# Issue condition of the per-chunk residual-row and modulation-row loads on the sync queue

A Trainium2 kernel in raw Bass, reviewed for correctness before it was run.

## The reference

~~~python
import numpy as np
import jax
import jax.numpy as jnp
def _softmax(x, axis=-1):
    return jax.nn.softmax(x, axis=axis)
def _gelu(x):
    return jax.nn.gelu(x, approximate=True)
def _silu(x):
    return jax.nn.silu(x)
def _sigmoid(x):
    return jax.nn.sigmoid(x)
def _layernorm(x, axis=-1, eps=1e-05):
    m = jnp.mean(x, axis=axis, keepdims=True)
    v = jnp.var(x, axis=axis, keepdims=True)
    return (x - m) / jnp.sqrt(v + eps)
def _scatter_add(tgt, idx, src, axis=0):
    return tgt.at[idx].add(src)
def _segment_sum(src, seg, n):
    return jax.ops.segment_sum(src, seg, n)
kernel_name = 'mk_cond_resid_d2_seqx_r4_96a3a3'
def setup_inputs(seed: int=0):
    np.random.seed(seed)
    _w = jnp.asarray
    def _rec_inputs():
        import jax
        import jax.numpy as jnp
        _rk = jax.random.key(seed)
        x = -0.0002928 + 1 * jax.random.normal(jax.random.fold_in(_rk, 1), (32, 64, 256), jnp.float32)
        _lenS = 64 - jax.random.randint(jax.random.fold_in(_rk, 7), (32,), 0, max(1, 64 // 4) + 1, jnp.int32)
        _lenS2 = 64 - jax.random.randint(jax.random.fold_in(_rk, 8), (32,), 0, max(1, 64 // 4) + 1, jnp.int32)
        cond_256 = -0.106481 + 1.03144 * jax.random.normal(jax.random.fold_in(_rk, 12), (32, 64), jnp.float32)
        _validS = jnp.arange(64)[None, :] < _lenS[:, None]
        _validS2 = jnp.arange(64)[None, :] < _lenS2[:, None]
        _causal = jnp.tril(jnp.ones((64, 64), dtype=bool))
        mask_SxS_bk1 = jnp.broadcast_to(_validS[0:1, :], (64, 64))
        return (x, cond_256, mask_SxS_bk1)
    x, cond_256, mask_SxS_bk1 = _rec_inputs()
    def _L0_cond_setup():
        import jax, jax.numpy as jnp
        import numpy as np
        EPS = 1e-06
        key = jax.random.key(seed)
        ks = jax.random.split(key, 8)
        B, S, E, C = (2, 512, 256, 64)
        x = jax.random.normal(ks[0], (B, S, E), dtype=jnp.float32)
        mask = jnp.triu(jnp.ones((S, S), dtype=bool), k=1)
        conditioning = jax.random.normal(ks[1], (B, C), dtype=jnp.float32)
        sc = 1.0 / np.sqrt(E)
        Wq = jax.random.normal(ks[2], (E, E), dtype=jnp.float32) * sc
        Wk = jax.random.normal(ks[3], (E, E), dtype=jnp.float32) * sc
        Wv = jax.random.normal(ks[4], (E, E), dtype=jnp.float32) * sc
        Wo = jax.random.normal(ks[5], (E, E), dtype=jnp.float32) * sc
        rms_scale = jnp.ones((E,), dtype=jnp.float32)
        Wc = jax.random.normal(ks[6], (2 * E, C), dtype=jnp.float32) * 0.02
        bc = jax.random.normal(ks[7], (2 * E,), dtype=jnp.float32) * 0.02
        return {'x': x, 'mask': mask, 'conditioning': conditioning, 'Wq': Wq, 'Wk': Wk, 'Wv': Wv, 'Wo': Wo, 'rms_scale': rms_scale, 'Wc': Wc, 'bc': bc}
    _L0_cond_all = _L0_cond_setup()
    _L0_cond_in = {k: v for k, v in _L0_cond_all.items() if k in ('Wq', 'Wk', 'Wv', 'Wo', 'rms_scale', 'Wc', 'bc')}
    del _L0_cond_all
    def _L1_cond_setup():
        import jax, jax.numpy as jnp
        import numpy as np
        D_MODEL = 256
        D_T = 64
        N_HEADS = 16
        HIDDEN = 4 * D_MODEL
        EPS = 1e-06
        def _tc_rmsnorm(x, t, gw, gb, bw, bb):
            g = (t @ gw.T + gb)[:, None, :]
            b = (t @ bw.T + bb)[:, None, :]
            inv_rms = jax.lax.rsqrt(jnp.mean(x * x, axis=-1, keepdims=True) + EPS)
            return g * x * inv_rms + b
        def _attention(x, Wq, Wk, Wv, Wo):
            B, L, D = x.shape
            H = N_HEADS
            dh = D // H
            scale = np.sqrt(dh).astype(np.float32)
            q = (x @ Wq.T).reshape(B, L, H, dh)
            k = (x @ Wk.T).reshape(B, L, H, dh)
            v = (x @ Wv.T).reshape(B, L, H, dh)
            attn = jnp.einsum('blhd,bmhd->bhlm', q, k) / scale
            p = jax.nn.softmax(attn, axis=-1)
            o = jnp.einsum('bhlm,bmhd->blhd', p, v).reshape(B, L, D)
            return o @ Wo.T
        def _swiglu(x, gate_w, hid_w, out_w):
            return jax.nn.silu(x @ gate_w.T) * (x @ hid_w.T) @ out_w.T
        key = jax.random.key(seed)
        ks = jax.random.split(key, 20)
        B, L = (8, 256)
        s_d = 1.0 / np.sqrt(D_MODEL)
        s_t = 1.0 / np.sqrt(D_T)
        s_h = 1.0 / np.sqrt(HIDDEN)
        return {'x': jax.random.normal(ks[0], (B, L, D_MODEL), jnp.float32), 't': jax.random.normal(ks[1], (B, D_T), jnp.float32), 'Wq': jax.random.normal(ks[2], (D_MODEL, D_MODEL), jnp.float32) * s_d, 'Wk': jax.random.normal(ks[3], (D_MODEL, D_MODEL), jnp.float32) * s_d, 'Wv': jax.random.normal(ks[4], (D_MODEL, D_MODEL), jnp.float32) * s_d, 'Wo': jax.random.normal(ks[5], (D_MODEL, D_MODEL), jnp.float32) * s_d, 'g1w': jax.random.normal(ks[6], (D_MODEL, D_T), jnp.float32) * s_t, 'g1b': jnp.ones((D_MODEL,), jnp.float32), 'b1w': jax.random.normal(ks[7], (D_MODEL, D_T), jnp.float32) * s_t, 'b1b': jnp.zeros((D_MODEL,), jnp.float32), 'g2w': jax.random.normal(ks[8], (D_MODEL, D_T), jnp.float32) * s_t, 'g2b': jnp.ones((D_MODEL,), jnp.float32), 'b2w': jax.random.normal(ks[9], (D_MODEL, D_T), jnp.float32) * s_t, 'b2b': jnp.zeros((D_MODEL,), jnp.float32), 'gate_w': jax.random.normal(ks[10], (HIDDEN, D_MODEL), jnp.float32) * s_d, 'hid_w': jax.random.normal(ks[11], (HIDDEN, D_MODEL), jnp.float32) * s_d, 'out_w': jax.random.normal(ks[12], (D_MODEL, HIDDEN), jnp.float32) * s_h}
    _L1_cond_all = _L1_cond_setup()
    _L1_cond_in = {k: v for k, v in _L1_cond_all.items() if k in ('Wq', 'Wk', 'Wv', 'Wo', 'g1w', 'g1b', 'b1w', 'b1b', 'g2w', 'g2b', 'b2w', 'b2b', 'gate_w', 'hid_w', 'out_w')}
    del _L1_cond_all
    return {'x': x, 'cond_256': cond_256, 'mask_SxS_bk1': mask_SxS_bk1, 'L0_cond_Wq': _L0_cond_in['Wq'], 'L0_cond_Wk': _L0_cond_in['Wk'], 'L0_cond_Wv': _L0_cond_in['Wv'], 'L0_cond_Wo': _L0_cond_in['Wo'], 'L0_cond_rms_scale': _L0_cond_in['rms_scale'], 'L0_cond_Wc': _L0_cond_in['Wc'], 'L0_cond_bc': _L0_cond_in['bc'], 'L1_cond_Wq': _L1_cond_in['Wq'], 'L1_cond_Wk': _L1_cond_in['Wk'], 'L1_cond_Wv': _L1_cond_in['Wv'], 'L1_cond_Wo': _L1_cond_in['Wo'], 'L1_cond_g1w': _L1_cond_in['g1w'], 'L1_cond_g1b': _L1_cond_in['g1b'], 'L1_cond_b1w': _L1_cond_in['b1w'], 'L1_cond_b1b': _L1_cond_in['b1b'], 'L1_cond_g2w': _L1_cond_in['g2w'], 'L1_cond_g2b': _L1_cond_in['g2b'], 'L1_cond_b2w': _L1_cond_in['b2w'], 'L1_cond_b2b': _L1_cond_in['b2b'], 'L1_cond_gate_w': _L1_cond_in['gate_w'], 'L1_cond_hid_w': _L1_cond_in['hid_w'], 'L1_cond_out_w': _L1_cond_in['out_w']}
def reference(x, cond_256, mask_SxS_bk1, L0_cond_Wq, L0_cond_Wk, L0_cond_Wv, L0_cond_Wo, L0_cond_rms_scale, L0_cond_Wc, L0_cond_bc, L1_cond_Wq, L1_cond_Wk, L1_cond_Wv, L1_cond_Wo, L1_cond_g1w, L1_cond_g1b, L1_cond_b1w, L1_cond_b1b, L1_cond_g2w, L1_cond_g2b, L1_cond_b2w, L1_cond_b2b, L1_cond_gate_w, L1_cond_hid_w, L1_cond_out_w):
    import jax
    import jax.numpy as jnp
    def _L0_cond_ref(x, mask, conditioning, Wq, Wk, Wv, Wo, rms_scale, Wc, bc):
        import jax, jax.numpy as jnp
        import numpy as np
        EPS = 1e-06
        B, S, E = x.shape
        H = 16
        D = E // H
        scale = D ** (-0.5)
        def proj(W):
            return (x @ W.T).reshape(B, S, H, D).transpose(0, 2, 1, 3)
        q, k, v = (proj(Wq), proj(Wk), proj(Wv))
        scores = jnp.einsum('bhsd,bhtd->bhst', q, k) * scale
        scores = jnp.where(mask[None, None, :, :], -jnp.inf, scores)
        attn = jax.nn.softmax(scores, axis=-1)
        out = jnp.einsum('bhst,bhtd->bhsd', attn, v)
        out = out.transpose(0, 2, 1, 3).reshape(B, S, E)
        out = out @ Wo.T
        rms = jnp.sqrt(jnp.mean(out * out, axis=-1, keepdims=True) + EPS)
        xn = out / rms * rms_scale
        mod = jax.nn.silu(conditioning) @ Wc.T + bc
        shift, sc = jnp.split(mod, 2, axis=-1)
        xn = xn * (1.0 + sc[:, None, :]) + shift[:, None, :]
        return xn
    def _L1_cond_ref(x, t, Wq, Wk, Wv, Wo, g1w, g1b, b1w, b1b, g2w, g2b, b2w, b2b, gate_w, hid_w, out_w):
        import jax, jax.numpy as jnp
        import numpy as np
        D_MODEL = 256
        D_T = 64
        N_HEADS = 16
        HIDDEN = 4 * D_MODEL
        EPS = 1e-06
        def _tc_rmsnorm(x, t, gw, gb, bw, bb):
            g = (t @ gw.T + gb)[:, None, :]
            b = (t @ bw.T + bb)[:, None, :]
            inv_rms = jax.lax.rsqrt(jnp.mean(x * x, axis=-1, keepdims=True) + EPS)
            return g * x * inv_rms + b
        def _attention(x, Wq, Wk, Wv, Wo):
            B, L, D = x.shape
            H = N_HEADS
            dh = D // H
            scale = np.sqrt(dh).astype(np.float32)
            q = (x @ Wq.T).reshape(B, L, H, dh)
            k = (x @ Wk.T).reshape(B, L, H, dh)
            v = (x @ Wv.T).reshape(B, L, H, dh)
            attn = jnp.einsum('blhd,bmhd->bhlm', q, k) / scale
            p = jax.nn.softmax(attn, axis=-1)
            o = jnp.einsum('bhlm,bmhd->blhd', p, v).reshape(B, L, D)
            return o @ Wo.T
        def _swiglu(x, gate_w, hid_w, out_w):
            return jax.nn.silu(x @ gate_w.T) * (x @ hid_w.T) @ out_w.T
        x = x + _attention(_tc_rmsnorm(x, t, g1w, g1b, b1w, b1b), Wq, Wk, Wv, Wo)
        return x + _swiglu(_tc_rmsnorm(x, t, g2w, g2b, b2w, b2b), gate_w, hid_w, out_w)
    x = x + _L0_cond_ref(x, mask_SxS_bk1, cond_256, L0_cond_Wq, L0_cond_Wk, L0_cond_Wv, L0_cond_Wo, L0_cond_rms_scale, L0_cond_Wc, L0_cond_bc)
    x = x + _L1_cond_ref(x, cond_256, L1_cond_Wq, L1_cond_Wk, L1_cond_Wv, L1_cond_Wo, L1_cond_g1w, L1_cond_g1b, L1_cond_b1w, L1_cond_b1b, L1_cond_g2w, L1_cond_g2b, L1_cond_b2w, L1_cond_b2b, L1_cond_gate_w, L1_cond_hid_w, L1_cond_out_w)
    return x
_drawn_inputs = setup_inputs
def setup_inputs(seed=0):
    import zlib
    import numpy as np
    out = dict(_drawn_inputs(seed))
    spreads = {'L0_cond_rms_scale': (1.0, 0.2),
     'L1_cond_g1b': (1.0, 0.2),
     'L1_cond_b1b': (0.0, 0.1),
     'L1_cond_g2b': (1.0, 0.2),
     'L1_cond_b2b': (0.0, 0.1)}
    factors = {'L0_cond_bc': 2.69}
    for name, (base, spread) in spreads.items():
        noise = np.random.default_rng([zlib.crc32(name.encode()), seed]).standard_normal(out[name].shape)
        drawn = base * np.exp(spread * noise) if base else spread * noise
        out[name] = jnp.asarray(drawn.astype(out[name].dtype))
    for name, factor in factors.items():
        out[name] = (out[name] * factor).astype(out[name].dtype)
    return out
~~~

## The kernel before

This version passed the check below.

Parts that the change does not touch are left out, as marked.

~~~python
from contextlib import ExitStack
import concourse.bass as bass
from concourse import mybir
ALU = mybir.AluOpType
ACT = mybir.ActivationFunctionType
AX = mybir.AxisListType
F32 = mybir.dt.float32
F32R = mybir.dt.float32r
U8 = mybir.dt.uint8
P = 128
NB, S, D = 32, 64, 256
H, DH = 16, 16
DT = 64
HID = 1024
KT = D // P
NP = H // 2
DE = DH + 1
NT = 2
TC = NT * P
NCH = NB * S // TC
CB = TC // S
NR = 4
NJ = HID // P
EPS = 1e-6
SCALE = DH ** -0.5
BIG = 1e30
WBLK = 512
WCOL = {w: WBLK * n for n, w in enumerate(["k0", "q0", "v0", "o0", "k1", "q1", "v1", "o1"])}
WCOL["gate"], WCOL["hid"], WCOL["out"] = 4096, 4096 + 2 * HID, 4096 + 4 * HID
NWB = (4096 + 6 * HID) // WBLK
W_ORDER = [
# ... lines 32 to 34 left out
W_BLOCK = {
# ... lines 36 to 39 left out
LO_DVE, HI_POOL, NSTAGE = 8, 8, 5
CHAINS = [
# ... lines 42 to 44 left out
NCHAIN = len(CHAINS)
CHAIN_OF = {x: a for a, x in enumerate(CHAINS)}
K_BANK = [0, 3, 1, 7, 6, 0, 3, 6, 7, 2, 7, 7, 7, 5, 3, 2]
Q_BANK = [1, 0, 2, 4, 3, 7, 6, 7, 4, 3, 2, 2, 0, 4, 4, 0]
V_BANK = [2, 1, 3, 3, 0, 2, 3, 6, 7, 7, 3, 7, 7, 0, 5, 2]
OT_BANK = [7, 3, 5, 6, 4, 7, 3, 1, 5, 7, 5, 3, 3, 4, 1, 2]
Y_BANK = [3, 6, 7, 3, 0, 7, 7, 3, 6, 1, 2, 3, 3, 2, 3, 2]
XT_BANK = [4, 3, 1, 6, 4, 2, 3, 5, 6, 7, 4, 2, 3, 4, 2, 0]
S_BANK = [
    [3, 4, 5, 6], [0, 4, 5, 6], [0, 1, 2, 7], [0, 1, 2, 7], [2, 4, 5, 6], [0, 4, 5, 7],
    [0, 1, 2, 5], [3, 4, 5, 6], [1, 4, 5, 6], [2, 4, 5, 6], [1, 2, 3, 4], [1, 2, 3, 4],
    [2, 3, 5, 7], [1, 4, 5, 7], [0, 1, 3, 5], [0, 4, 6, 7],
]
T_BANK = [
    [4, 2, 3, 7], [4, 5, 6, 4], [6, 2, 7, 5], [1, 0, 1, 0], [3, 3, 1, 2], [6, 2, 3, 6],
    [5, 2, 2, 3], [2, 1, 1, 7], [1, 1, 7, 7], [6, 7, 5, 7], [5, 3, 1, 6], [0, 0, 4, 1],
    [1, 2, 0, 2], [0, 1, 0, 4], [4, 4, 0, 1], [4, 2, 2, 4],
]
OUT_BANK = [(2, 3), (5, 6), (0, 1), (1, 2), (0, 1), (1, 2)]
GU_BANK = [
    [3, 4, 0, 1, 0, 1, 2, 3], [1, 2, 3, 4, 1, 2, 1, 2], [4, 5, 1, 2, 3, 4, 0, 1],
    [0, 1, 5, 6, 0, 1, 4, 5], [6, 7, 0, 1, 6, 7, 2, 3], [0, 1, 0, 1, 6, 7, 0, 1],
    [4, 5, 6, 7, 4, 5, 2, 3], [6, 7, 4, 5, 6, 7, 3, 4],
]
ACC_BANK = [0, 0, 6, 2, 5, 3, 1, 0]
LAST_ACC_BANK = (0, 2)
MOD_ROWS_BANK, MODT_BANK = 7, 2
SWAP = 6
NS = 2
WARM = 9
NPROB, NPT, NX1 = 4, 5, 5
def pair(t, lo, hi):
    return t[:, lo:hi + 1, :]
def build(nc, a_in, out):
    ctx = ExitStack()
    with ctx:
        def sb(name, shape, dt=F32):
            return ctx.enter_context(nc.sbuf_tensor(name, shape, dt))
        def sem(name):
            return ctx.enter_context(nc.semaphore(name))
        def slots(name, n, shape, dt=F32):
            return [sb(f"{name}{i}", shape, dt) for i in range(n)]
        ps = ctx.enter_context(nc.psum_tensor("ps", [P, 8, 512], F32))
        mod_dram = nc.dram_tensor("mod_rows_dram", [NB, 2 * D], F32, kind="Internal").ap()
        w_hi = sb("w_hi", [P, NWB * WBLK], F32R)
        w_lo = sb("w_lo", [P, NWB * WBLK], F32R)
        w_stage = sb("w_stage", [P, NSTAGE, WBLK])
        ident = sb("ident", [P, P])
        sel_r = sb("sel_r", [P, 2, S], F32R)
        parity = sb("parity", [P, 2])
        mask_u8 = sb("mask_u8", [P, S], U8)
        mask_neg = sb("mask_neg", [P, 2 * NR, S], F32R)
        modb = sb("modb", [P, 4 * KT])
        modT = sb("modT", [P, 4, KT, NB])
        neg_half = sb("neg_half", [P, NT])
        eps_row = sb("eps_row", [P, NT])
        x_T = slots("x_T", 2, [P, KT, TC])
        x_row = slots("x_row", 2, [P, NT, D])
        mod_tile = slots("mod_tile", 2, [P, NT, 2 * D])
        in_hi = slots("in_hi", NS, [P, KT, TC], F32R)
        in_lo = slots("in_lo", NS, [P, KT, TC], F32R)
        q_T = slots("q_T", NS, [P, KT, TC])
        k_par = slots("k_par", NS, [P, KT, 2, TC])
        v_pairs = slots("v_pairs", NS, [P, NT, 2, NP, 2 * DE])
        row_max = slots("row_max", NR, [P, 2 * NR])
        probs = slots("probs", NPROB, [P, 2 * NR * S])
        probs_T = slots("probs_T", NPT, [P, NR * P])
        row_sum, inv_row = (slots(n, NR, [P, 2 * NR]) for n in ("row_sum", "inv_row"))
        inv_sum = sb("inv_sum", [P, NT, H])
        o_row = slots("o_row", 2, [P, NT, D])
        o_hi = slots("o_hi", 2, [P, NT, KT, P], F32R)
        o_lo = slots("o_lo", 2, [P, NT, KT, P], F32R)
        x1_all = sb("x1", [P, NX1, NT, D])
        x2_all = sb("x2", [P, 2, NT, D])
        sumsq_y, mean_y, root_y = (sb(n, [P, 2, NT]) for n in ("sumsq_y", "mean_y", "root_y"))
        sumsq_x, mean_x, root_x = (sb(n, [P, 2, NT]) for n in ("sumsq_x", "mean_x", "root_x"))
        xs_row = slots("xs_row", 2, [P, NT, D])
        xs_g = slots("xs_g", 2, [P, KT, TC])
        ff_hi = slots("ff_hi", 2, [P, KT, TC], F32R)
        ff_lo = slots("ff_lo", 2, [P, KT, TC], F32R)
        h_hi = slots("h_hi", 2, [P, 2, TC], F32R)
        h_lo = slots("h_lo", 2, [P, 2, TC], F32R)
        def halves(t):
            return t.rearrange("p (j s) -> p j s", j=2)
        gate_t = [halves(w_stage[:, n, :]) for n in range(2)]
        gate_s = halves(w_stage[:, 2, :])
        h_T = [halves(w_stage[:, 3 + n, :]) for n in range(2)]
        x1 = [x1_all[:, n] for n in range(NX1)]
        x2 = [x2_all[:, n] for n in range(2)]
        cond = x1_all[0:DT].rearrange("p n t f -> p (n t f)")
        cond_in = cond[:, 0:NB + 2 * D + 4 * D]
        condT, wcT = cond[:, 0:NB], cond[:, NB:NB + 2 * D]
        modw = [cond[:, NB + 2 * D + D * i:NB + 2 * D + D * i + D] for i in range(4)]
        cond_tanh, condT_silu = (cond[:, NB * n + 6 * D:NB * n + 6 * D + NB] for n in (1, 2))
        mod_rows = x1[4][0:NB].rearrange("p t f -> p (t f)")
        rows_in = x2_all[0:NB].rearrange("p n t f -> p (n t f)")[:, 0:3 * D]
        bc_rows, rms_rows = rows_in[:, 0:2 * D], rows_in[:, 2 * D:3 * D]
        def by_slot(name, n):
            return [sem(f"{name}{i}") for i in range(n)]
        w_landed = by_slot("w_landed", NSTAGE)
        w_hi_dve, w_hi_act, w_hi_pool = sem("w_hi_dve"), sem("w_hi_act"), sem("w_hi_pool")
        w_lo_dve, w_lo_pool, warm_set = sem("w_lo_dve"), sem("w_lo_pool"), sem("warm_set")
        mask_landed, consts_landed, set_up = sem("mask_landed"), sem("consts_landed"), sem("set_up")
        ident_ready, ones_set, ones_cleared, roots_set = (
            sem("ident_ready"), sem("ones_set"), sem("ones_cleared"), sem("roots_set"))
        parity_ready, sel_ready, mask_ready = sem("parity_ready"), sem("sel_ready"), sem("mask_ready")
        cond_ready, silu_ready = sem("cond_ready"), sem("silu_ready")
        mod_rows_mm, modT_mm = sem("mod_rows_mm"), sem("modT_mm")
        mod_chain, modT_done, mod_stored = sem("mod_chain"), sem("modT_done"), sem("mod_stored")
        xT_landed, rows_landed = by_slot("xT_landed", 2), by_slot("rows_landed", 2)
        stored = by_slot("stored", NX1)
        in_hi_ready, in_lo_ready = sem("in_hi_ready"), sem("in_lo_ready")
        k_ready, q_ready, v_ready = sem("k_ready"), sem("q_ready"), sem("v_ready")
        k_copied, q_copied, v_copied = sem("k_copied"), sem("q_copied"), sem("v_copied")
        scores_ready, max_ready, shift_done = sem("scores_ready"), sem("max_ready"), sem("shift_done")
        probs_ready, pT_ready, pT_copied = sem("probs_ready"), sem("pT_ready"), sem("pT_copied")
        pv_ready, inv_ready, o_ready = sem("pv_ready"), sem("inv_ready"), sem("o_ready")
        summed, inv_row_ready, normed = sem("summed"), sem("inv_row_ready"), sem("normed")
        oT_ready, o_hi_ready, o_lo_ready = sem("oT_ready"), sem("o_hi_ready"), sem("o_lo_ready")
        y_ready, squared_y, mean_y_ready, root_y_ready = (
            sem("y_ready"), sem("squared_y"), sem("mean_y_ready"), sem("root_y_ready"))
        row_shifted, y_mod_ready, x1_ready, x2_ready = (
            sem("row_shifted"), sem("y_mod_ready"), sem("x1_ready"), sem("x2_ready"))
        squared_x, mean_x_ready, root_x_ready = sem("squared_x"), sem("mean_x_ready"), sem("root_x_ready")
        xs_ready, xsT_ready, gain_ready, bias_ready = (
            sem("xs_ready"), sem("xsT_ready"), sem("gain_ready"), sem("bias_ready"))
        sum_ready = sem("sum_ready")
        ff_hi_ready, ff_lo_ready, gu_ready = sem("ff_hi_ready"), sem("ff_lo_ready"), sem("gu_ready")
        tanh_ready, gate_ready, h_ready = sem("tanh_ready"), sem("gate_ready"), sem("h_ready")
        h_hi_ready, h_lo_ready, h_lo_last, h_used = (
            sem("h_hi_ready"), sem("h_lo_ready"), sem("h_lo_last"), sem("h_used"))
        res_ready = sem("res_ready")
        block = ctx.enter_context(nc.Block())
        def wait(eng, s, count):
            if count > 0:
                eng.wait_ge(s, count)
        def weight(name):
            n = W_ORDER.index(name)
            return (w_lo_dve, n + 1) if n < LO_DVE else (w_lo_pool, n + 1 - LO_DVE)
        def weight_hi_of(n):
            if n == 0:
                return w_hi_dve, 1
            return (w_hi_act, n) if n < HI_POOL else (w_hi_pool, n + 1 - HI_POOL)
        def by_seq(t):
            return t.rearrange("p k (b s) -> p k b s", s=S)
        def mod_of(which, c):
            return modT[:, which, :, c * CB:c * CB + CB].unsqueeze(3).to_broadcast([P, KT, CB, S])
        def w_parts(name, k, c0, n, width=D):
            at = WCOL[name] + k * width + c0
            return w_hi[:, at:at + n], w_lo[:, at:at + n]
        def mod_rows_read():
            return mod_chain, 2
        def modT_read():
            return modT_done, 1
        def k_read(a):
            return k_copied, a + 1
        def q_read(a):
            return q_copied, a + 1
        def v_read(a):
            return v_copied, a + 1
        def scores_read(a, r):
            return shift_done, NR * a + r + 1
        def pT_read(a, r):
            return pT_copied, NR * a + r + 1
        def out_read(a):
            return o_ready, a + 1
        def oT_read(a):
            return o_lo_ready, a + 1
        def y_read(a):
            c, l = CHAINS[a]
            return (y_mod_ready, x2_ready)[l], c + 1
        def xsT_read(a):
            return gain_ready, a + 1
        def gu_read(k, g):
            return h_ready, 4 * k + g + 1
        def acc_read(k):
            return res_ready, k + 1
        @block.sync
        def _(sp):
            def load_xT(c):
                if c >= 2:
                    sp.wait_ge(in_lo_ready, CHAIN_OF[c - 2, 0] + 1)
                sp.dma_start(x_T[c % 2][:], a_in["xT"][c]).then_inc(xT_landed[c % 2], 16)
            def load_w(name):
                n = W_ORDER.index(name)
                if n >= NSTAGE:
                    sp.wait_ge(*weight(W_ORDER[n - NSTAGE]))
                at = WBLK * W_BLOCK[name]
                sp.dma_start(w_stage[:, n % NSTAGE, :], a_in["weights"][:, at:at + WBLK])\
                    .then_inc(w_landed[n % NSTAGE], 16)
            def load_mask():
                sp.dma_start(mask_u8[:], a_in["mask"]).then_inc(mask_landed, 16)
            def load_consts():
                sp.dma_start(cond_in, a_in["cond"]).then_inc(consts_landed, 16)
                sp.dma_start(rows_in, a_in["rows"].partition_broadcast(NB)).then_inc(consts_landed, 16)
                sp.dma_start(modb[:], a_in["modb"]).then_inc(consts_landed, 16)
            def store_mods():
                sp.wait_ge(mod_chain, 3)
                sp.dma_start(mod_dram, mod_rows).then_inc(mod_stored, 16)
            def load_rows(c):
                if c == 0:
                    sp.wait_ge(mod_stored, 16)
                wait(sp, x1_ready, c - 1)
                sp.dma_start(x_row[c % 2][:], a_in["x"][c].rearrange("t p f -> p t f"))\
                    .then_inc(rows_landed[c % 2], 16)
                for b in range(CB):
                    sp.dma_start(mod_tile[c % 2][S * (b % 2):S * (b % 2) + S, b // 2, :],
                                 mod_dram[c * CB + b].partition_broadcast(S))\
                        .then_inc(rows_landed[c % 2], 16)
            def last_store(t):
                c = NCH - 1
                sp.wait_ge(res_ready, NCH + t)
                sp.dma_start(out[c, t], x1[c % NX1][:, t, :]).then_inc(stored[c % NX1], 16)
            def store(c):
                sp.wait_ge(res_ready, c + 1)
                sp.dma_start(out[c].rearrange("t p f -> p t f"), x1[c % NX1]).then_inc(stored[c % NX1], 16)
            load_w("k0")
            load_xT(0)
            load_mask()
            load_w("q0")
            load_w("v0")
            load_consts()
            load_w("o0")
            load_w("k1")
            load_w("q1")
            load_xT(1)
            load_xT(2)
            load_w("v1")
            load_w("o1")
            load_xT(3)
            store_mods()
            load_w("g0")
            load_w("g2")
            load_xT(4)
            load_rows(0)
            load_rows(1)
            load_w("h0")
            load_w("h2")
            load_w("u0")
            load_w("u1")
            load_w("g1")
            load_rows(2)
            load_w("g3")
            load_w("h1")
            load_w("h3")
            load_xT(5)
            load_w("u2")
            load_rows(3)
            load_w("u3")
            load_xT(6)
            load_rows(4)
            load_xT(7)
            load_rows(5)
            load_rows(6)
            store(0)
            load_rows(7)
            store(1)
            store(2)
            store(3)
            store(4)
            store(5)
            store(6)
            last_store(0)
            last_store(1)
            for c in range(NX1):
                sp.wait_ge(stored[c], 16 * (len(range(c, NCH, NX1)) + (c == (NCH - 1) % NX1)))
        @block.gpsimd
        def _(pool):
            def set_up_ident():
                pool.memset(ident[:], 0.0).then_inc(set_up, 1)
                pool.memset(neg_half[:], -0.5).then_inc(roots_set, 1)
                pool.memset(eps_row[:], EPS).then_inc(roots_set, 1)
                pool.wait_ge(set_up, 1)
                pool.affine_select(out=ident[:], in_=ident[:], compare_op=ALU.not_equal, fill=1.0,
                                   base=0, pattern=[[-1, P]], channel_multiplier=1).then_inc(ident_ready, 1)
            def set_up_values(n):
                pool.memset(v_pairs[n][:], 0.0).then_inc(set_up, 1)
                pool.wait_ge(set_up, n + 2)
                pool.memset(v_pairs[n][0:S, :, :, :, DH:DE], 1.0).then_inc(ones_set, 1)
                pool.memset(v_pairs[n][S:P, :, :, :, DE + DH:2 * DE], 1.0).then_inc(ones_set, 1)
                pool.wait_ge(ones_set, 2 * n + 2)
            def weight_hi(name):
                n = W_ORDER.index(name)
                at = slice(WBLK * W_BLOCK[name], WBLK * W_BLOCK[name] + WBLK)
                pool.wait_ge(w_landed[n % NSTAGE], 16 * (n // NSTAGE + 1))
                pool.tensor_copy(w_hi[:, at], w_stage[:, n % NSTAGE, :]).then_inc(w_hi_pool, 1)
            def weight_lo(name):
                n = W_ORDER.index(name)
                at = slice(WBLK * W_BLOCK[name], WBLK * W_BLOCK[name] + WBLK)
                pool.wait_ge(*weight_hi_of(n))
                pool.tensor_tensor(w_lo[:, at], w_stage[:, n % NSTAGE, :], w_hi[:, at], ALU.subtract)\
                    .then_inc(w_lo_pool, 1)
            def clear_sums(a):
                pool.wait_ge(pv_ready, NR * (a - NS + 1))
                pool.memset(v_pairs[a % NS][0:S, :, :, :, DH:DE], 0.0).then_inc(ones_cleared, 1)
                pool.wait_ge(ones_cleared, a - SWAP + 1)
            def shift_row(c):
                pool.wait_ge(rows_landed[c % 2], 16 * (1 + CB) * (c // 2 + 1))
                pool.tensor_tensor(x_row[c % 2][:], x_row[c % 2][:], mod_tile[c % 2][:, :, D:2 * D], ALU.add)\
                    .then_inc(row_shifted, 1)
            def root_of_y(c):
                if c == 0:
                    pool.wait_ge(roots_set, 2)
                pool.wait_ge(squared_y, c + 1)
                pool.tensor_tensor(mean_y[:, c % 2, :], sumsq_y[:, c % 2, :], eps_row[:], ALU.add)\
                    .then_inc(mean_y_ready, 1)
                pool.wait_ge(mean_y_ready, c + 1)
                pool.tensor_tensor(root_y[:, c % 2, :], mean_y[:, c % 2, :], neg_half[:], ALU.pow)\
                    .then_inc(root_y_ready, 1)
            def new_x1(c):
                if c == 0:
                    pool.wait_ge(modT_done, 1)
                pool.wait_ge(row_shifted, c + 1)
                pool.wait_ge(y_mod_ready, c + 1)
                if c >= NX1:
                    pool.wait_ge(stored[c % NX1], 16 * (c // NX1))
                pool.tensor_tensor(x1[c % NX1], mod_tile[c % 2][:, :, 0:D], x_row[c % 2][:], ALU.add)\
                    .then_inc(x1_ready, 1)
            def root_of_x(a):
                pool.wait_ge(squared_x, a + 1)
                pool.tensor_tensor(mean_x[:, a % 2, :], sumsq_x[:, a % 2, :], eps_row[:], ALU.add)\
                    .then_inc(mean_x_ready, 1)
                pool.wait_ge(mean_x_ready, a + 1)
                pool.tensor_tensor(root_x[:, a % 2, :], mean_x[:, a % 2, :], neg_half[:], ALU.pow)\
                    .then_inc(root_x_ready, 1)
            def bias_in(a):
                c, l = CHAINS[a]
                pool.wait_ge(gain_ready, a + 1)
                pool.tensor_tensor(by_seq(xs_g[a % 2][:]), by_seq(xs_g[a % 2][:]), mod_of(2 * l + 1, c),
                                   ALU.add).then_inc(bias_ready, 1)
            def add_residuals(c):
                pool.wait_ge(x2_ready, c + 1)
                pool.wait_ge(xs_ready, CHAIN_OF[c, 1] + 1)
                pool.tensor_tensor(x1[c % NX1], x1[c % NX1], x2[c % 2], ALU.add).then_inc(sum_ready, 1)
            def normalise(a, r):
                n, nth = NR * a + r, NR * (a - SWAP) + r
                by_head = probs[n % NPROB][:].rearrange("p (g s) -> p g s", s=S)
                pool.wait_ge(inv_row_ready, nth + 1)
                pool.tensor_tensor(by_head, by_head, inv_row[r][:].unsqueeze(2).to_broadcast([P, 2 * NR, S]),
                                   ALU.mult).then_inc(normed, 1)
            def hidden_lo(k, g):
                q = 4 * k + g
                pool.wait_ge(h_hi_ready, q + 1)
                pool.tensor_tensor(h_lo[q % 2][:], h_T[q % 2], h_hi[q % 2][:], ALU.subtract)\
                    .then_inc(h_lo_ready, 1)
            set_up_ident()
            set_up_values(0)
            set_up_values(1)
            weight_hi("g0")
            weight_lo("g0")
            weight_hi("g2")
            weight_lo("g2")
            shift_row(0)
            root_of_y(0)
            shift_row(1)
            new_x1(0)
            weight_hi("h0")
            weight_lo("h0")
            root_of_x(0)
            weight_hi("h2")
            weight_hi("u0")
            weight_lo("h2")
            weight_lo("u0")
            bias_in(0)
            shift_row(2)
            weight_hi("u1")
            weight_hi("g1")
            root_of_y(1)
            weight_lo("u1")
            new_x1(1)
            weight_hi("g3")
            weight_lo("g1")
            weight_lo("g3")
            root_of_x(1)
            weight_hi("h1")
            weight_lo("h1")
            weight_hi("h3")
            weight_lo("h3")
            shift_row(3)
            bias_in(1)
            weight_hi("u2")
            weight_lo("u2")
            weight_hi("u3")
            root_of_y(2)
            weight_lo("u3")
            new_x1(2)
            root_of_x(2)
            shift_row(4)
            root_of_x(3)
            bias_in(2)
            clear_sums(6)
            add_residuals(0)
            bias_in(3)
            root_of_y(3)
            normalise(6, 0)
            clear_sums(7)
            new_x1(3)
            normalise(6, 1)
            normalise(6, 2)
            normalise(6, 3)
            root_of_x(4)
# ... lines 446 to 554 left out
        def _(act):
# ... lines 556 to 563 left out
            def input_hi(a):
# ... lines 565 to 567 left out
                else:
                    act.wait_ge(bias_ready, CHAIN_OF[c, 0] + 1)
                wait(act, v_ready, a - NS + 1)
                src = x_T[c % 2] if l == 0 else xs_g[CHAIN_OF[c, 0] % 2]
                act.activation(in_hi[a % NS][:], src[:], ACT.Copy).then_inc(in_hi_ready, 1)
            def copy_keys(a):
                if a == 0:
                    act.wait_ge(parity_ready, 1)
                act.wait_ge(k_ready, a + 1)
                wait(act, scores_ready, a - NS + 1)
                for par in range(2):
                    ins = act.activation(k_par[a % NS][:, :, par, :],
# ... lines 580 to 582 left out
            def copy_queries(a):
                act.wait_ge(q_ready, a + 1)
                wait(act, scores_ready, a - NS + 1)
                act.activation(q_T[a % NS][:].rearrange("p k s -> p (k s)"), ps[:, Q_BANK[a], :], ACT.Copy)\
                    .then_inc(q_copied, 1)
# ... lines 588 to 620 left out
            def squares_of_y(c):
                a = CHAIN_OF[c, 0]
                act.wait_ge(y_ready, a + 1)
                wait(act, y_mod_ready, c - 1)
# ... lines 625 to 642 left out
            def ff_input_hi(k):
                a = CHAIN_OF[k, 1]
                act.wait_ge(bias_ready, a + 1)
                wait(act, gu_ready, NJ * (k - 1))
# ... lines 647 to 974 left out
        def _(dve):
# ... lines 976 to 1017 left out
            def input_lo(a):
                c, l = CHAINS[a]
                src = x_T[c % 2] if l == 0 else xs_g[CHAIN_OF[c, 0] % 2]
                dve.wait_ge(in_hi_ready, a + 1)
                dve.tensor_tensor(in_lo[a % NS][:], src[:], in_hi[a % NS][:], ALU.subtract).then_inc(in_lo_ready, 1)
            def maximum(a, r):
                dve.wait_ge(scores_ready, a + 1)
                wait(dve, shift_done, NR * (a - 1) + r + 1)
                dve.tensor_reduce(row_max[r][:], ps[:, S_BANK[a][r], :].rearrange("p (g s) -> p g s", s=S),
# ... lines 1027 to 1058 left out
            def modulate_y(c):
                dve.wait_ge(rows_landed[c % 2], 16 * (1 + CB) * (c // 2 + 1))
                dve.wait_ge(root_y_ready, c + 1)
                for t in range(NT):
                    ins = dve.scalar_tensor_tensor(
                        out=mod_tile[c % 2][:, t, 0:D], in0=ps[:, Y_BANK[CHAIN_OF[c, 0]], D * t:D * t + D],
                        scalar=root_y[:, c % 2, t:t + 1], in1=mod_tile[c % 2][:, t, 0:D],
                        op0=ALU.mult, op1=ALU.mult)
                ins.then_inc(y_mod_ready, 1)
            def new_x2(c):
                a = CHAIN_OF[c, 1]
                dve.wait_ge(y_ready, a + 1)
                dve.wait_ge(x1_ready, c + 1)
# ... lines 1072 to 1090 left out
            def ff_input_lo(k):
                dve.wait_ge(ff_hi_ready, k + 1)
                dve.tensor_tensor(ff_lo[k % 2][:], xs_g[CHAIN_OF[k, 1] % 2][:], ff_hi[k % 2][:], ALU.subtract)\
                    .then_inc(ff_lo_ready, 1)
            def hidden(k, g):
# ... lines 1096 to 1445 left out
        def _(pe):
# ... lines 1447 to 1522 left out
            def scores(a, *readers):
# ... lines 1524 to 1536 left out
                for t in range(NT):
                    for m in range(KT):
                        for r in range(NR):
                            rows = slice(32 * r, 32 * r + 32)
                            to = P * (KT * t + m)
                            for b in range(2):
                                at = S * (2 * t + b)
                                mm = pe.matmul(ps[S * b:S * b + S, S_BANK[a][r], to:to + P],
                                               q_T[a % NS][rows, m, at:at + S], k_par[a % NS][rows, m, :, at:at + S],
                                               start=l == 1, stop=True, skip_group_check=True)
                mm.then_inc(scores_ready, 1)
            def transpose_probs(a, r, *readers):
                n = NR * a + r
# ... lines 1550 to 1973 left out
def kernel(**inputs):
# ... lines 1975 to 1998 left out
    aps = {n: nc.dram_tensor(f"in_{n}", v.shape, mybir.dt.from_np(v.dtype), kind="ExternalInput").ap()
           for n, v in arrays.items()}
    out = nc.dram_tensor("out", (NCH, NT, P, D), F32, kind="ExternalOutput").ap()
# ... lines 2002 to 2005 left out
~~~

## The change

The sync engine prefetches each chunk's residual rows and modulation rows with `load_rows(c)`. The change ties that prefetch to compute progress: the loads of chunk c are issued only after the score matmuls of that chunk's first attention chain have completed. The rows are needed only near the end of that chain, so the aim is to keep these five small DMAs out of the way of weight and input loads until the chunk is really in progress.

~~~diff
--- before.py
+++ after.py
@@ -241,8 +241,9 @@
             def store_mods():
                 sp.wait_ge(mod_chain, 3)
                 sp.dma_start(mod_dram, mod_rows).then_inc(mod_stored, 16)
             def load_rows(c):
+                sp.wait_ge(scores_ready, CHAIN_OF[c, 0] + 1)
                 if c == 0:
                     sp.wait_ge(mod_stored, 16)
                 wait(sp, x1_ready, c - 1)
                 sp.dma_start(x_row[c % 2][:], a_in["x"][c].rearrange("t p f -> p t f"))\
~~~

## The check

The check is the build for the chip, then a run in the instruction-level simulator with its race detector on. The run must end, and the outputs must be finite and agree with the reference within bounds. The ways it can end:

A. it passes
B. a data race: two accesses to the same memory (SBUF, PSUM or DRAM) that nothing orders, a PSUM bank conflict among them
C. a semaphore race: a wait that different increments can meet, or an increment or clear that is not ordered with a wait and can change what the wait sees
D. deadlock or hang: instructions wait on each other for ever, whether the build finds the cycle, the simulator stops, or the run times out
E. NaN or inf turns up in an output or on the way
F. wrong values: finite, but they differ from the reference by more than the check allows
G. a read of memory that was never written or still holds another tile's data, or an access out of bounds
H. the build refuses the kernel: no space, an operand or instruction that the hardware rules do not allow, or a check of the builder such as low-precision accumulation
I. the chip stops the program with an error

## The review, before the run

The edit adds one wait to `load_rows`, and a wait can only remove orderings, so new data hazards are not the concern. The concern is what now sits behind that wait. SP is one in-order queue, and Pool is another that consumes these rows at fixed places in its program.

**Chain numbering.** `CHAINS` is not shown but can be recovered. Pool runs `root_of_x(3)` before `new_x1(3)`, and `add_residuals(0)` follows soon after, so chain 3 is (0,1). The old program finishes, although `load_xT(5)` stands before `load_rows(3)` and Pool runs `shift_row(3)` before `bias_in(1)`. Therefore (3,0) must come before (1,1), and it is chain 4. The alternation then makes (4,0) chain 6. The new thresholds on `scores_ready` are 1, 2, 3, 5 and 7 for c = 0 to 4.

**c = 0, 1, 2.** Chains 0 to 2 use xT 0 to 2 and the layer-0 weights. All of these are issued on SP before the matching `load_rows`. Their scores should not need row data, so these waits look satisfiable.

**c = 3.** `load_rows(3)` now waits for `scores_ready` >= 5. Pool blocks in `shift_row(3)`, and behind it stand `bias_in(1)`, the `u2`/`u3` splits, `root_of_y(2)` and `new_x1(2)`. On SP, `u3` waits behind the same load. Chain 4's scores must then need none of these. `input_lo(4)` is safe, because the old `load_xT(5)` already required it ahead of `u2`. Whether ACT runs `input_hi(5)` or `squares_of_x(2)` before the chain-4 key copy is hidden, so this place is doubtful.

**c = 4, the least trusted place.** The old condition was `x1_ready` >= 3. The new one is `scores_ready` >= 7, which means chain 6's scores. Pool's order is `root_of_x(2)`, `shift_row(4)`, `root_of_x(3)`, `bias_in(2)`, `clear_sums(6)`, `add_residuals(0)`, `bias_in(3)`, `root_of_y(3)`. Until chain 6's scores finish, everything after `shift_row(4)` is frozen.

The bank tables show how late those scores are:
- `S_BANK[6]` is [0, 1, 2, 5] and `T_BANK[5]` is [6, 2, 3, 6]. If scores(6) came before transpose (5,1), bank 2 would have to be drained by shift (6,2). That shift presumably reuses `probs[2]`, which transpose (5,2) still needs. So scores(6) follow transpose (5,1).
- Bank 0 carries `K_BANK[5]`, `S_BANK[5][0]`, `OUT_BANK[4]`, `Y_BANK[4]` and `S_BANK[6][0]`. In the natural order scores(6) overwrite y of chain 4, and the reader guard is `y_read(4)`, that is `y_mod_ready` >= 4.
- `modulate_y(3)` has `dve.wait_ge(root_y_ready, c + 1)`, which needs Pool's `root_of_y(3)`. That call is behind `shift_row(4)`.

In that order the cycle is: SP `load_rows(4)` → PE scores(6) → DVE `modulate_y(3)` → Pool `root_of_y(3)` → Pool `shift_row(4)` → the rows of chunk 4.

If y(4) were placed after scores(6), the normalised row of chain 3 would remain. It needs `root_of_x(3)`, which is also behind `shift_row(4)`. DVE and PE would very probably reach it before a whole further chain of softmax and transposes.

**Later chunks.** `store(0)` stands behind `load_rows(6)` on SP, and `new_x1(5)` waits `stored[0]` >= 16. Under the new wait, chunk 5's residual also depends on the scores of (6,0). This is a second possible cycle.

**Checked and safe.**
- `scores_ready` is incremented once per chain by PE in program order and never cleared, so the wait is monotonic and no semaphore race appears.
- The `rows_landed` total is unchanged at 16 * (1 + CB) per load.
- Reuse of `x_row` and `mod_tile` is still guarded by `wait(sp, x1_ready, c - 1)`.
- `mod_dram` is still guarded by `mod_stored`.
- `sp.wait_ge` is the ordinary form, so the build has nothing to refuse.
- No arithmetic, shape or initialisation changes. If the run ended, the values would be the old ones.

The only way to pass is for no engine to reach a consumer of frozen Pool work before scores 4, 6, 8, 10 and 12. The Pool program shifts rows about two chains ahead, which argues strongly against that.

Chances: A 7%, B 1%, C 1%, D 89%, E 0.5%, F 0.5%, G 0.5%, H 0.3%, I 0.2%.

Forecast: D

## The result

The version deadlocked.

~~~text
DeadlockException: Deadlock detected!
simulate(): machine quiescent with 10 timeline(s) still parked — deadlock:
  core 0 I-133: parked on SemWait { wait: SyncWait { sync_type: semaphore, id: 145, ant_name: Some("scores_ready"), wait_mode: sem_ge_imm, wait_value: Some(7), wait_reg: None }, receive_overhead_ns: 0 }
  core 0 I-1792: parked on SemWait { wait: SyncWait { sync_type: semaphore, id: 170, ant_name: Some("root_x_ready"), wait_mode: sem_ge_imm, wait_value: Some(4), wait_reg: None }, receive_overhead_ns: 11 }
  core 0 I-300: parked on SemWait { wait: SyncWait { sync_type: semaphore, id: 130, ant_name: Some("rows_landed0"), wait_mode: sem_ge_imm, wait_value: Some(240), wait_reg: None }, receive_overhead_ns: 35 }
  core 0 I-302: parked on DeviceAcquire { device: Engine { engine: Pool, component: WAIT_STAGE }, role: OTHER, parts: DeviceParts { mask: 65535, mode: 0 } }
  core 0 I-304: parked on DeviceAcquire { device: Engine { engine: Pool, component: WAIT_STAGE }, role: OTHER, parts: DeviceParts { mask: 65535, mode: 0 } }
  core 0 I-306: parked on DeviceAcquire { device: Engine { engine: Pool, component: WAIT_STAGE }, role: OTHER, parts: DeviceParts { mask: 65535, mode: 0 } }
  core 0 I-308: parked on DeviceAcquire { device: Engine { engine: Pool, component: WAIT_STAGE }, role: OTHER, parts: DeviceParts { mask: 65535, mode: 0 } }
  core 0 I-311: parked on DeviceAcquire { device: Engine { engine: Pool, component: WAIT_STAGE }, role: OTHER, parts: DeviceParts { mask: 65535, mode: 0 } }
  core 0 I-3785: parked on SemWait { wait: SyncWait { sync_type: semaphore, id: 171, ant_name: Some("xs_ready"), wait_mode: sem_ge_imm, wait_value: Some(4), wait_reg: None }, receive_overhead_ns: 12 }
  core 0 I-857: parked on SemWait { wait: SyncWait { sync_type: semaphore, id: 174, ant_name: Some("bias_ready"), wait_mode: sem_ge_imm, wait_value: Some(3), wait_reg: None }, receive_overhead_ns: 4 }
  Core 0: PE waits for DVE, DVE waits for PL, PL waits for SP, SP waits for PE.
  Core 0: PE is stuck at I-3785 (EventSemaphore, just before kernel.py:1612): xs_ready (Sem171) is 3 and must be >= 4. DVE I-1794 (TensorScalarPtr, kernel.py:1081) would add 1, but comes 2 instructions after I-1792, where DVE is stuck; 12 more instructions would add to it.
  Core 0: DVE is stuck at I-1792 (EventSemaphore, just before kernel.py:1081): root_x_ready (Sem170) is 3 and must be >= 4. PL I-304 (TensorTensor, kernel.py:369) would add 1, but comes 2 instructions after I-300, where PL is stuck; 12 more instructions would add to it.
[cut]
~~~

## The repair

A later version passed the same check. Against the failing version:

~~~diff
--- before.py
+++ after.py
@@ -236,19 +236,20 @@
                 sp.dma_start(mask_u8[:], a_in["mask"]).then_inc(mask_landed, 16)
             def load_consts():
                 sp.dma_start(cond_in, a_in["cond"]).then_inc(consts_landed, 16)
                 sp.dma_start(rows_in, a_in["rows"].partition_broadcast(NB)).then_inc(consts_landed, 16)
                 sp.dma_start(modb[:], a_in["modb"]).then_inc(consts_landed, 16)
             def store_mods():
                 sp.wait_ge(mod_chain, 3)
                 sp.dma_start(mod_dram, mod_rows).then_inc(mod_stored, 16)
             def load_rows(c):
-                sp.wait_ge(scores_ready, CHAIN_OF[c, 0] + 1)
+                if c > 0:
+                    sp.wait_ge(scores_ready, CHAIN_OF[c - 1, 0] + 1)
                 if c == 0:
                     sp.wait_ge(mod_stored, 16)
                 wait(sp, x1_ready, c - 1)
                 sp.dma_start(x_row[c % 2][:], a_in["x"][c].rearrange("t p f -> p t f"))\
                     .then_inc(rows_landed[c % 2], 16)
                 for b in range(CB):
                     sp.dma_start(mod_tile[c % 2][S * (b % 2):S * (b % 2) + S, b // 2, :],
                                  mod_dram[c * CB + b].partition_broadcast(S))\
                         .then_inc(rows_landed[c % 2], 16)
~~~

## Why

**The fault.** The line `sp.wait_ge(scores_ready, CHAIN_OF[c, 0] + 1)` makes the row loads of chunk c wait for the scores of chunk c's own first chain. At chunk 4, Pool consumes those rows in front of work that PE needs before it can reach those scores.

**Which call is stuck.** Pool is parked on `rows_landed0` >= 240. `shift_row` waits for `16 * (1 + CB) * (c // 2 + 1)`. With CB = 256 / 64 = 4 that is 80 * (c // 2 + 1), so 240 on slot 0 means c = 4. `shift_row(3)` stands earlier in Pool's program, so the rows of chunk 3 had landed. SP is parked on `scores_ready` >= 7, and the new line is SP's only wait on that semaphore. SP is therefore in `load_rows(4)`, and `CHAIN_OF[4, 0]` is 6.

**The order on each engine.**
- SP: `load_rows(3)`, `load_w("u3")`, `load_xT(6)`, then `load_rows(4)`, whose wait comes before its DMAs.
- Pool: `root_of_x(2)`, `shift_row(4)`, `root_of_x(3)`, `bias_in(2)`.
- DVE: the wait at I-1792, then I-1794, which would raise `xs_ready`.
- PE: the wait at I-3785 on `xs_ready` >= 4. PE is stopped there, in the printed code only `scores` raises `scores_ready`, and the tool says that SP waits for PE, so the seventh increment lies further on in PE's stream.

**The cycle.** SP waits for PE's seventh score increment. PE waits for DVE's fourth `xs_ready`. DVE waits for `root_x_ready` >= 4, which is the `root_of_x(3)` increment, since that helper increments once per call for a = 0, 1, 2, 3. Pool cannot reach it, because `shift_row(4)` in front of it waits for the rows that SP has not issued. The tool prints the same ring: "PE waits for DVE, DVE waits for PL, PL waits for SP, SP waits for PE."

ACT, parked on `bias_ready` >= 3, is not a link of the printed ring. `bias_in(2)` is behind the same `shift_row(4)`.

Before the change, `load_rows(4)` needed only `x1_ready` >= 3, from `new_x1(2)`. Pool runs that before `shift_row(4)`, so no cycle arose there.

**The repair.** The index change from `c` to `c - 1` removes the fault. Pool calls `root_of_x(4)` after `new_x1(3)`, with `root_of_x(3)` already issued before it. With the review's argument that (3,0) comes before (1,1), this makes chain 4 chunk 3's first chain, and `load_rows(4)` now waits for `scores_ready` >= 5. In the failing run SP had already passed that same count in `load_rows(3)`, so the condition is one the stuck machine had met. In `load_rows(4)` SP no longer waits for PE work that lies behind `shift_row(4)`. This breaks the cycle itself and is not a silencing of the check.

The guard `if c > 0` does not cure anything by itself. The failing run passed `load_rows(0)` with its wait in place. The guard is needed because `c - 1` would otherwise look up chunk -1.

**Not settled.** The value of `scores_ready` at the stop is cut from the message; it was at least 5 and below 7. Whether the failing form would also have stopped at chunks 5 to 7 is not run. Whether the repaired wait gives any gain in time is not shown.

## On a chip

It would hang on a chip too: the cycle consists of semaphore waits on in-order instruction streams, and no timing can satisfy it. The Trainium skill's page "Debugging Trainium Hangs" lists an unsatisfiable set of semaphore waits as a cause of kernel hangs; a chip run of this version is not run.

## The review in hindsight

The forecast was right, and so was the place: `load_rows(4)` with `scores_ready` >= 7, and `shift_row(4)` freezing the rest of Pool's program. The deciding step was to turn the new wait into a number and then list what Pool holds behind `shift_row(4)`.

The weak point is the link named first, which the run neither confirms nor refutes. The review wrote the cycle through "PE scores(6) → DVE `modulate_y(3)` → Pool `root_of_y(3)`", by a long argument over PSUM banks about an assumed PE order. The run closed through `root_of_x(3)` and `xs_ready` instead, which the review kept only as a fallback: "the normalised row of chain 3 would remain". In the printed Pool program `root_of_x(3)` follows directly after `shift_row(4)`, ahead of `root_of_y(3)`, so it was the simpler first candidate.

The doubt about c = 3 came to nothing: SP and Pool both got past that load in the failing run.

## What to carry to other kernels

When a prefetch on an in-order queue is given a later issue condition, find its first consumer and list everything that consumer's engine runs behind it. If the new condition depends on any of that work, however indirectly through other engines, the kernel deadlocks. Work out the threshold for every trip: here chunks 0 to 3 passed and chunk 4 did not, because the distance between consumer and condition changes from trip to trip. A condition one stage earlier can be safe where the stage's own condition is not.
